# Two-layer graph network: attention aggregation, then message passing over sorted edges

A Trainium2 kernel in Tile, and a series of changes to it. Each change is traced through the code, then its result is given.

Layer 0 computes per-node features and logs per-edge messages to DRAM; a second phase sums them and writes `x1d` and the projected rows `pd`. Layer 1 then walks the edges in steps of up to two 128-edge tiles, seven steps to a full group of `GT = 14` tiles. For a step, GpSimd gathers rows of `pd`, VectorE builds the one-hot `oT`, TensorE forms `qp`, `stage_b` adds and rectifies the message in the gathered tile, and `stage_c` sums it by destination into the PSUM tile `agg`. The `Side` object spreads each group's follow-on work (`finish`, `prep`) and the one `check` over later steps through `pump` and `end`. Tile derives the semaphores from the reads and writes, and the slots of each tag bound how far the stages can run ahead.

## The inputs

The reference program's inputs, by name, type and shape:

~~~text
x: float32 [12500, 256]
src: int32 [200000]
dst: int32 [200000]
edge_weight: float32 [200000]
L0_gnn_W: float32 [2, 4, 256, 32]
L0_gnn_b: float32 [2, 4, 32]
L0_gnn_att: float32 [1, 4, 64]
L0_gnn_scale: float32 [2, 4, 32]
L0_gnn_offset: float32 [2, 4, 32]
L1_gnn_W_msg: float32 [512, 256]
L1_gnn_b_msg: float32 [256]
L1_gnn_W_upd: float32 [512, 256]
L1_gnn_b_upd: float32 [256]
L1_gnn_gamma: float32 [256]
L1_gnn_beta: float32 [256]
~~~

## The kernel

This version passes the check below. Parts that the changes do not touch are left out, as marked.

~~~python
from collections import defaultdict, deque
from contextlib import ExitStack
import concourse.bass as bass
import concourse.tile as tile
from concourse import mybir
from concourse._compat import with_exitstack
import concourse._compat as _compat
def _warn_once_fixed(msg, *args, **kwargs):
    kwargs.pop("level", None)
_compat.warn_once_per_call_stack = _warn_once_fixed
_compat.log.warn_once_per_call_stack = _warn_once_fixed
FT = mybir.dt.float32
FR = mybir.dt.float32r
BF = mybir.dt.bfloat16
I32 = mybir.dt.int32
AF = mybir.ActivationFunctionType
OP = mybir.AluOpType
AX = mybir.AxisListType
P = 128
D = 256
HD = 128
H = 4
GT = 14
NR = 16
RW = 4
MW = HD + H + 2
CAPR = 608
CZ = 128
TG = 256
AT = {
# ... lines 31 to 47 left out
BIG = 4096.0
MAGIC = 1.5 * 2.0 ** 23
GC = 8
BB = 4
EPS_H = 1e-9
EPS_N = 1e-5
class Side:
    def __init__(self):
        self.due = defaultdict(deque)
        self.step = None
    def add(self, step, *pieces):
        for f in pieces:
            if f is not None:
                self.due[step].append(f)
    def begin(self, step):
        for k in sorted(k for k in self.due if k < step):
            self.run(k)
        self.step = step
    def pump(self):
        q = self.due.get(self.step)
        if q:
            q.popleft()()
# ... lines 70 to 73 left out
    def end(self):
        self.run(self.step)
    def drain(self):
        for k in sorted(self.due):
            self.run(k)
# ... lines 79 to 98 left out
):
    nc = tc.nc
    N = x.shape[0]
    E = src.shape[0]
    NB = -(-N // P)
    NT = -(-E // P)
    GE = GT * P
    NG = -(-E // GE)
    ROWS = NB * P
    ntile = [min(GT, NT - g * GT) for g in range(NG)]
    def nrows(t):
        return min(P, E - t * P)
    eng = mybir.EngineType
# ... lines 112 to 114 left out
    consts = ctx.enter_context(tc.tile_pool(name="consts", bufs=1))
    dram = ctx.enter_context(tc.tile_pool(name="dram", bufs=1, space=bass.MemoryType.DRAM))
    NBX = NB + 1
    NBE = NBX + NBX % 2
    GR = P * NR // RW
    log = dram.tile([NB * CAPR + (NG + 1) * GR, RW * MW], FT, name="log")
    reld = dram.tile([NG, P * NR], BF, name="reld")
    x1d = dram.tile([ROWS, D], FT, name="x1d")
    pd = dram.tile([ROWS, D], FT, name="pd")
    yd = dram.tile([ROWS, D], FT, name="yd")
    def bcast_row(ap1d, n):
        return ap1d.rearrange("(o n) -> o n", o=1).to_broadcast([P, n])
    srcf = consts.tile([P, NT], FT, name="srcf")
    rel = consts.tile([P, NT], FT, name="rel")
    srci = srcf.bitcast(I32)
    basei = consts.tile([1, NG], I32, name="basei")
    baseB = consts.tile([P, NG], FT, name="baseB")
    baseP = consts.tile([P, NG], FT, name="baseP")
    dcol = consts.tile([P, NG], FT, name="dcol")
    atts = consts.tile([P, NB, H], FT, name="atts")
    dpj = consts.tile([P, P], FT, name="dpj")
    ident = consts.tile([P, P], FT, name="ident")
    tri = consts.tile([P, P], FT, name="tri")
    iotac = consts.tile([P, P], FT, name="iotac")
    pcol = consts.tile([P, 1], FT, name="pcol")
    ones = consts.tile([P, P], FT, name="ones")
    epsh = consts.tile([P, 1], FT, name="epsh")
    epsn = consts.tile([P, 1], FT, name="epsn")
    pos = consts.tile([NBX, 1], FT, name="pos")
    mx = consts.tile([NBX, 1], FT, name="mx")
    over = consts.tile([NBX, 1], FT, name="over")
# ... lines 146 to 157 left out
    w0s = consts.tile([P, 2, 8, 32], FT, name="w0s")
    b0b = consts.tile([P, D], FT, name="b0b")
    atb = consts.tile([P, 2, H, 32], FT, name="atb")
    scb = consts.tile([P, D], FT, name="scb")
    ofb = consts.tile([P, D], FT, name="ofb")
    mvs = consts.tile([P, NB, 2], FT, name="mvs")
    rsd = consts.tile([P, NB], FT, name="rsd")
    nmr = consts.tile([P, NB], FT, name="nmr")
# ... lines 166 to 172 left out
    def load_norm_consts():
        nc.scalar.dma_start(scb, bcast_row(sc0.rearrange("o h k -> (o h k)"), D))
        nc.scalar.dma_start(ofb, bcast_row(of0.rearrange("o h k -> (o h k)"), D))
    def base_reg(g):
        return nc.sync.value_load(basei[0:1, g:g + 1], min_val=0, max_val=N - P)
    with ExitStack() as l0:
        dcp = l0.enter_context(tc.tile_pool(name="dcp", bufs=1))
        meta = l0.enter_context(tc.tile_pool(name="meta", bufs=2))
        xin = l0.enter_context(tc.tile_pool(name="xin", bufs=4))
        feat = l0.enter_context(tc.tile_pool(name="feat", bufs=2))
        srt = l0.enter_context(tc.tile_pool(name="srt", bufs=2))
        msgp = l0.enter_context(tc.tile_pool(name="msgp", bufs=3))
        ps = l0.enter_context(tc.tile_pool(name="ps0", bufs=2, space=bass.MemoryType.PSUM))
        iotaw = dcp.tile([P, GR], FT, name="iotaw")
        iotab = dcp.tile([P, GT, NBX], BF, name="iotab")
        iotaq = dcp.tile([P, P, GT], BF, name="iotaq")
        iotar = dcp.tile([P, GT, NR], BF, name="iotar")
        later = dcp.tile([P, GT, GT, GC], BF, name="later")
        ones3 = dcp.tile([3, P], BF, name="ones3")
        bias3 = dcp.tile([3, D], BF, name="bias3")
        identb = dcp.tile([P, P], BF, name="identb")
        identr = dcp.tile([P, P], FR, name="identr")
        identk = dcp.tile([P, P], BF, name="identk")
        lessb = dcp.tile([P, P], BF, name="lessb")
        onesb = dcp.tile([P, 1], BF, name="onesb")
        less = dcp.tile([P, P], FT, name="less")
        less4 = dcp.tile([P, P], FT, name="less4")
        step = dcp.tile([P, P], FT, name="step")
        pcol1 = dcp.tile([P, 1], FT, name="pcol1")
        roww = dcp.tile([P, RW], FT, name="roww")
        begun = dcp.tile([NBX, NG], FT, name="begun")
        nbig = dcp.tile([P, 1], FT, name="nbig")
        nc.vector.memset(nbig, -BIG)
        quart = dcp.tile([P, 1], FT, name="quart")
        capc = dcp.tile([P, 1], FT, name="capc")
        mid = dcp.tile([NBX, 1], FT, name="mid")
        GZ = NG // 2
# ... lines 210 to 232 left out
        brow = dcp.tile([1, NG], I32, name="brow")
        bf = dcp.tile([1, NG], FT, name="bf")
        topc = dcp.tile([1, NG], FT, name="topc")
# ... lines 236 to 247 left out
        TC = GC * GT
# ... lines 249 to 253 left out
        def meta_load(c):
            t0, nt, full = meta_span(c)
            raw[c] = []
            for i, ap in enumerate((src, dst, ew)):
                r = meta.tile([P, P], ap.dtype, name=f"mr{i}", bufs=1)
# ... lines 259 to 266 left out
        def meta_tasks(c):
            t0, nt, full = meta_span(c)
            st = {}
            def cast(i):
                def f():
                    st["c", i] = meta.tile([P, P], FT, name=f"mf{i}", bufs=1)
                    nc.vector.tensor_copy(st["c", i][:nt], raw[c][i][:nt])
                return f
            def column(i):
                def f():
                    st["pt", i] = ps.tile([P, 512], FT, name="tp", bufs=1)
                    nc.tensor.transpose(st["pt", i][:, :nt], (st["c", i] if i < 2 else raw[c][i])[:nt], ident[:nt, :nt])
                return f
            def keep(i):
                def f():
                    if i == 2:
                        st["adj"] = meta.tile([P, TC], FT, name="adj", bufs=1)
                    to = (srcf[:, t0:t0 + nt], rel[:, t0:t0 + nt], None if i < 2 else st["adj"][:, :nt])[i]
                    nc.scalar.copy(to, st["pt", i][:, :nt])
                return f
            def block():
                blk[c] = meta.tile([P, TC], BF, name="blk")
                em[c] = meta.tile([P, TC, 5], BF, name="em")
# ... lines 290 to 292 left out
                s = st["s"] = meta.tile([P, TC], I32, name="mi", bufs=1)
# ... lines 294 to 301 left out
            def high():
                nc.scalar.copy(em[c][:, :nt, 2], st["adj"][:, :nt])
            def rest():
                nc.vector.tensor_tensor(st["adj"][:, :nt], st["adj"][:, :nt], em[c][:, :nt, 2], op=OP.subtract)
            def mid():
                nc.scalar.copy(em[c][:, :nt, 3], st["adj"][:, :nt])
            def low():
                nc.vector.tensor_tensor(em[c][:, :nt, 4], st["adj"][:, :nt], em[c][:, :nt, 3], op=OP.subtract)
# ... lines 310 to 323 left out
            def turn():
                st["b"] = meta.tile([P, GT, GC], BF, name="bt", bufs=1)
                nc.vector.tensor_copy(st["b"], blk[c].rearrange("p (g t) -> p t g", t=GT))
            def pairs():
                e = st["e"] = meta.tile([P, GT, GT, GC], BF, name="e", bufs=1)
                nc.vector.tensor_tensor(e, st["b"][:, None].to_broadcast([P, GT, GT, GC]),
                                        st["b"][:, :, None].to_broadcast([P, GT, GT, GC]), op=OP.is_equal)
            def mask():
                nc.vector.tensor_tensor(st["e"], st["e"], later, op=OP.mult)
            def count():
# ... lines 334 to 338 left out
                twin[c] = meta.tile([P, GT, GC], FT, name="twin")
# ... lines 340 to 345 left out
        xb = {}
        F3 = {}
        def load_group(g):
            if g < NG:
                b = base_reg(g) if g else 0
                xw[g] = xin.tile([P, D], FT, name="xw")
                nc.sync.dma_start(xw[g], x[bass.ds(b, P), :])
            if g < NB:
                xb[g] = xin.tile([P, D], FT, name="xb")
                n = min(P, N - g * P)
                if n < P:
                    nc.vector.memset(xb[g], 0.0)
                nc.sync.dma_start(xb[g][:n], x[g * P:g * P + n, :])
        def feat_tasks(g):
            ww, bb = g < NG, g < NB
            o0, o1 = (0 if bb else 1), (2 if ww else 1)
            lo, hi = o0 * HD, o1 * HD
            st = {}
            def flat(t):
                return t[:, lo:hi]
            def heads(t):
                return t[:, lo:hi].rearrange("p (a k) -> p a k", k=32)
            def transposes():
                tp = ps.tile([P, 512], FT, name="tp", bufs=1)
# ... lines 370 to 376 left out
            def keep():
                xT = feat.tile([P, 4, P], FT, name="xT")
                a, z = (0 if ww else 2), (4 if bb else 2)
                nc.scalar.copy(xT[:, a:z].rearrange("p c q -> p (c q)"), st["tp"][:, a * P:z * P])
                st["xT"] = xT
            def offsets():
                st["y"] = feat.tile([P, D], FT, name="y", bufs=3)
                nc.vector.tensor_tensor(st["y"], xb[g], ofb, op=OP.add)
            def project():
                fp = bank[g][:, 0:D] if ww else ps.tile([P, 512], FT, name="fs")[:, 0:D]
                nc.tensor.matmul(fp[:, lo:hi], ones3, bias3[:, lo:hi], start=True, stop=False)
                for o in range(o0, o1):
                    for c in range(2):
                        nc.tensor.matmul(
                            fp[:, o * HD:(o + 1) * HD], st["xT"][:, (2 + c) if o == 0 else c, :],
                            w0s[:, c, o * 4:(o + 1) * 4, :].rearrange("p a k -> p (a k)"),
                            start=False, stop=(o == o1 - 1 and c == 1))
                st["fp"] = fp
            def relu():
                st["R"] = feat.tile([P, D], FT, name="R")
                nc.scalar.activation(flat(st["R"]), st["fp"][:, lo:hi], AF.Relu)
            def att_mult():
                st["tm"] = feat.tile([P, D], FT, name="tm")
                nc.vector.tensor_tensor(flat(st["tm"]), flat(st["R"]),
                                        atb.rearrange("p o h k -> p (o h k)")[:, lo:hi], op=OP.mult)
            def mean_sum():
                st["m"] = feat.tile([P, 2 * H], FT, name="m")
                nc.vector.tensor_reduce(st["m"][:, o0 * H:o1 * H], heads(st["R"]), AX.X, OP.add)
            def att_sum():
                st["a"] = feat.tile([P, 2 * H], FT, name="a")
                nc.vector.tensor_reduce(st["a"][:, o0 * H:o1 * H], heads(st["tm"]), AX.X, OP.add)
            def centre():
                st["F"] = F3[g] = feat.tile([P, D + H], FT, name="F", bufs=4)
# ... lines 410 to 413 left out
            def leaky_n():
                a = st["a"][:, H:2 * H]
                nc.vector.scalar_tensor_tensor(st["F"][:, D:D + H], a, 0.2, a, op0=OP.mult, op1=OP.max)
            def leaky_s():
                a = st["a"][:, 0:H]
                nc.vector.scalar_tensor_tensor(atts[:, g, :], a, 0.2, a, op0=OP.mult, op1=OP.max)
            def square():
                st["q"] = feat.tile([P, HD], FT, name="q")
                nc.scalar.activation(st["q"], st["F"][:, 0:HD], AF.Square)
            def var():
                st["v"] = feat.tile([P, H], FT, name="v")
                nc.vector.tensor_reduce(st["v"], st["q"].rearrange("p (h k) -> p h k", h=H), AX.X, OP.add)
            def root():
                nc.scalar.activation(st["v"], st["v"], AF.Sqrt, bias=epsh, scale=1.0 / 32)
            def rstd():
                nc.vector.reciprocal(st["v"], st["v"])
            def norm():
                c = st["F"][:, 0:HD].rearrange("p (h k) -> p h k", h=H)
                nc.vector.tensor_tensor(c, c, st["v"][:, :, None].to_broadcast([P, H, 32]), op=OP.mult)
            def scale():
                c = st["F"][:, 0:HD]
                nc.vector.tensor_tensor(c, c, scb[:, 0:HD], op=OP.mult)
            def put():
                nc.vector.tensor_tensor(st["y"][:, 0:HD], st["y"][:, 0:HD], st["F"][:, 0:HD], op=OP.add)
            def out_y():
                nc.sync.dma_start(yd[g * P:(g + 1) * P, :], st["y"])
            w = lambda f: f if ww else None
            k = lambda f: f if bb else None
            return dict(transposes=transposes, keep=keep, project=project, relu=relu, offsets=k(offsets),
                        att_mult=att_mult, mean_sum=mean_sum, att_sum=att_sum, centre=centre, leaky_n=w(leaky_n),
                        leaky_s=k(leaky_s), square=k(square), var=k(var), root=k(root), rstd=k(rstd),
                        norm=k(norm), scale=k(scale), put=k(put), out_y=k(out_y))
        scatters, zeros = [], []
        zero = dcp.tile([P, RW * MW], FT, name="zero")
# ... lines 448 to 454 left out
        def sort_tasks(g):
# ... lines 456 to 458 left out
            CH = [(0, 5), (5, 5), (10, 4)]
            def small(name, w=1, dt=FT, bufs=2, p=NBX):
                st[name] = srt.tile([p, w], dt, name=name, bufs=bufs)
                return st[name]
            def widen(k):
                def f():
                    if k == 0:
                        st["bx"] = srt.tile([P, GT, NBX], BF, name="bx")
                    h, t = GT // 2, j * GT + k * GT // 2
                    nc.scalar.copy(st["bx"][:, k * h:(k + 1) * h],
                                   blk[c][:, t:t + h, None].to_broadcast([P, h, NBX]))
                return f
            def hot():
                st["A"] = srt.tile([P, GT, NBX], BF, name="A", bufs=3)
                nc.vector.tensor_tensor(st["A"], iotab, st["bx"], op=OP.is_equal)
            def halves():
                A = st["A"]
                C = srt.tile([P, 7, NBX], BF, name="C")
                nc.vector.tensor_tensor(C, A[:, 0:7], A[:, 7:14], op=OP.add)
                st["C"] = [C[:, i] for i in range(7)]
            def ranks():
                bank[g] = ps.tile([P, 512], FT, name="fs")
# ... lines 481 to 484 left out
            def quarter():
                nc.scalar.activation(small("rows"), st["sm"][:NBX, 0:1], AF.Identity, bias=quart[:NBX], scale=1.0 / RW)
            def rows():
                r = st["rows"]
                nc.vector.tensor_scalar(r, r, MAGIC, -MAGIC, op0=OP.add, op1=OP.add)
            def begins():
                r = st["rows"]
                nc.tensor.matmul(st["sm"][:NBX, 1:2], less[:NBX, :NBX], r, start=True, stop=True)
                nc.tensor.matmul(st["V"], r.to_broadcast([NBX, P]), less4[:NBX, :NBE],
                                 start=True, stop=False)
                for i, v in enumerate(st["C"]):
                    nc.tensor.matmul(st["V"][:, :NBX], lessb, v, start=False, stop=(i == 6))
            def keep_begins():
                st["b0"] = begun[:, g:g + 1]
                nc.scalar.copy(st["b0"], st["sm"][:NBX, 1:2])
            def keep_v():
                nc.scalar.copy(small("v", NBE, FR, p=P), st["V"])
# ... lines 502 to 506 left out
            def reach():
                nc.vector.tensor_scalar(small("Z", GR, BF), iotaw[:NBX], st["b0"], None, op0=OP.is_ge)
            def place_mm(i):
                def f():
                    a, n = CH[i]
                    wp = st["w", i] = ps.tile([P, 512], FT, name="wp")
                    o = wp[:, :n * NBE].rearrange("p (t b) -> p t b", b=NBE)
                    nc.tensor.matmul(o, identr, st["v"][:, None, :].to_broadcast([P, n, NBE]),
                                     start=True, stop=False)
                    nc.tensor.matmul(o[:, :, :NBX], identk, st["A"][:, a:a + n],
                                     start=False, stop=True)
                return f
            def steps():
                nc.tensor.matmul(st["sm"][:NBX, 2:3], step[:NBX, :NBX], st["dl"], start=True, stop=True)
            def steps_keep():
                nc.scalar.copy(small("dh", 1, BF), st["sm"][:NBX, 2:3])
            def steps_low():
                nc.vector.tensor_tensor(small("dw", 1, BF), st["sm"][:NBX, 2:3], st["dh"], op=OP.subtract)
# ... lines 525 to 529 left out
            def index():
                nc.vector.tensor_tensor(small("ix", RW, I32, bufs=4, p=P), st["sm"][:, 4:4 + RW], roww, op=OP.add)
            def place_pick(t):
                def f():
                    i, k = divmod(t, 5)
                    if t == 0:
                        small("sl", GT, p=P)
                    nc.scalar.activation(small("junk", NBX, BF, p=P), st["w", i][:, k * NBE:k * NBE + NBX], AF.Relu,
                                         bias=nbig, accum_out=st["sl"][:, t:t + 1])
# ... lines 539 to 545 left out
            def hot_r():
                st["rh"] = srt.tile([P, GT, NR], BF, name="rh")
                nc.vector.tensor_tensor(st["rh"], iotar, st["r"][:, :, None].to_broadcast([P, GT, NR]),
                                        op=OP.is_equal)
            def goods():
                st["mv"] = srt.tile([P, GT, NR, 5], BF, name="mv")
                nc.vector.tensor_tensor(st["mv"], st["rh"][:, :, :, None].to_broadcast([P, GT, NR, 5]),
                                        em[c][:, tl, None, :].to_broadcast([P, GT, NR, 5]), op=OP.mult)
            def hot_q():
                st["qh"] = srt.tile([P, P, GT], BF, name="qh")
# ... lines 556 to 563 left out
            def rel_keep():
                nc.scalar.copy(small("rs", NR, BF, p=P), st["go"][:, :, 0])
            def rel_turn():
                st["tp"] = ps.tile([P, 512], FT, name="tp", bufs=1)
                nc.tensor.matmul(st["tp"][:NR, :P], st["rs"], identb, start=True, stop=True)
            def rel_row():
                nc.scalar.copy(small("rT", P, BF, p=NR), st["tp"][:NR, :P])
            def extras():
                m = st["m"] = msgp.tile([P, NR, MW], FT, name="m")
                nc.vector.tensor_copy(m[:, :, MW - 2], st["go"][:, :, 1])
                nc.vector.tensor_reduce(m[:, :, MW - 1], st["go"][:, :, 2:5], AX.X, OP.add)
            def rel_out():
                nc.sync.dma_start(reld[g].rearrange("(r p) -> r p", p=P), st["rT"])
            def rel_in():
                st["rr"] = srt.tile([P, P * NR], BF, name="rr")
                nc.sync.dma_start(st["rr"], bcast_row(reld[g], P * NR))
            def hot_n():
                oT = srt.tile([P, P * NR], FT, name="oT")
                nc.vector.tensor_scalar(oT, st["rr"], pcol1, None, op0=OP.is_equal)
                st["oT"] = oT.rearrange("p (r q) -> p r q", q=P)
            def message(i):
                def f():
                    r0, n = 3 * i, min(3, NR - 3 * i)
                    mp = st["mp", i] = ps.tile([P, 512], FT, name="mp", bufs=3)
                    for r in range(n):
                        nc.tensor.matmul(mp[:, r * (HD + H):(r + 1) * (HD + H)], st["oT"][:, r0 + r],
                                         F3[g][:, HD:], start=True, stop=True)
                return f
            def evict(i):
                def f():
                    r0, n = 3 * i, min(3, NR - 3 * i)
                    nc.scalar.copy(st["m"][:, r0:r0 + n, 0:HD + H],
                                   st.pop(("mp", i))[:, :n * (HD + H)].rearrange("p (r w) -> p r w", r=n))
                return f
            def scatter(k):
                def f():
                    ins = nc.gpsimd.indirect_dma_start(
                        out=log[:, :], out_offset=bass.IndirectOffsetOnAxis(ap=st["ix"][:, k:k + 1], axis=0),
                        in_=st["m"][:, k * RW:(k + 1) * RW].rearrange("p r w -> p (r w)"), in_offset=None).ins
                    tc.declare_no_dep(ins, group="log", reason="no two rows are the same")
                    tc.declare_no_dep(ins, group="zero", reason="other rows")
                    tc.add_to_no_dep_group("log", ins)
                    scatters.append(ins)
                    for p in zeros[-16:] if g >= GZ else zeros[:nz0] if g < 2 else []:
                        tc.add_manual_dep(ins, p.name, sync_dep, reason="the rows left over are zero")
# ... lines 609 to 628 left out
        bp = ps.tile([P, 512], FT, name="fs")
# ... lines 630 to 635 left out
        parts = [dcp.tile([3, D], BF, name=f"b{k}") for k in range(3)]
        left = dcp.tile([3, D], FT, name="bl")
# ... lines 638 to 647 left out
        def put_in(at, name, f):
            if f is not None:
                work[at + AT[name]].append(f)
# ... lines 651 to 669 left out
        lim = dcp.tile([P, 1], FT, name="lim")
        bad2 = dcp.tile([P, 1], FT, name="bad2")
# ... lines 672 to 685 left out
    late = ctx.enter_context(tc.tile_pool(name="late", bufs=1))
    bmb = late.tile([P, D], FT, name="bmb")
    wms = late.tile([P, 4, D], FT, name="wms")
    wmc = late.tile([P, 2, D], FT, name="wmc")
    xin = ctx.enter_context(tc.tile_pool(name="xin1", bufs=8))
    wk = ctx.enter_context(tc.tile_pool(name="wk", bufs=2))
# ... lines 692 to 694 left out
    Q = {}
# ... lines 696 to 698 left out
    def load_group(g):
        breg[g] = base_reg(g)
        xw[g] = xin.tile([P, D], FT, name="xw")
        nc.sync.dma_start(xw[g], x1d[bass.ds(breg[g], P), :])
    def prep(g, ps, b1, b2=1):
        st = {}
        c = [slice(0, P), slice(P, D)]
        def transposes():
            tp = ps.tile([P, D], FT, name="tp", bufs=b1)
            for i in range(2):
                nc.tensor.transpose(tp[:, c[i]], xw[g][:, c[i]], ident)
            st["tp"] = tp
        def keep():
            xT = wk.tile([P, D], FT, name="xT", bufs=4)
            nc.scalar.copy(xT, st["tp"])
            Q[g] = {"xT": xT}
        def mm0():
            st["qp"] = ps.tile([P, D], FT, name="qm", bufs=b2)
            nc.tensor.matmul(st["qp"], Q[g]["xT"][:, c[0]], wms[:, 2, :], start=True, stop=False)
        def mm1():
            nc.tensor.matmul(st["qp"], Q[g]["xT"][:, c[1]], wms[:, 3, :], start=False, stop=True)
        def bias():
            st["qf"] = wk.tile([P, D], FT, name="qf", bufs=1)
            nc.vector.tensor_tensor(st["qf"], st["qp"], bmb, op=OP.add)
        def high():
            st["qh"] = wk.tile([P, D], FR, name="qh", bufs=3)
            nc.vector.tensor_copy(st["qh"], st["qf"])
        def low():
            ql = wk.tile([P, D], FR, name="ql", bufs=3)
            nc.vector.tensor_tensor(ql, st["qf"], st["qh"].bitcast(FT), op=OP.subtract)
            Q[g]["hl"] = (st["qh"], ql)
        def add(work, s):
            work.add(s, transposes)
            work.add(s + 1, keep)
            work.add(s + 2, mm0)
            work.add(s + 3, mm1)
            work.add(s + 4, bias)
            work.add(s + 5, high, low)
        return add
    with ExitStack() as bar:
        lgp = bar.enter_context(tc.tile_pool(name="lgp", bufs=12))
        bw = bar.enter_context(tc.tile_pool(name="bw", bufs=2))
        ps = bar.enter_context(tc.tile_pool(name="ps1", bufs=2, space=bass.MemoryType.PSUM))
        iotap = ps.tile([P, P], FT, name="iotap", bufs=1)
# ... lines 743 to 750 left out
        S = {}
        nc.vector.tensor_copy(srci, srcf)
        owner = {b + i: (q, i, n) for q, (b, n) in enumerate(spans) for i in range(n)}
        SL = (CAPR - P) * RW // P
        PART = [(0, RW)] + [(a, min(RW, SL - a)) for a in range(0, SL, RW)]
        NK = len(PART)
        slots = log[:, :].rearrange("r (s w) -> (r s) w", w=MW)
        lg, oh2, sums = {}, {}, {}
        def log_load(b, k):
            a, n = PART[k]
            lg[b, k] = lgp.tile([P, 2, RW, MW], FT, name="lg")
# ... lines 762 to 767 left out
            if b == 0:
                for p in scatters[-32:]:
                    tc.add_manual_dep(ins, p.name, sync_dep, reason="all rows are in the log")
        def log_hot(b, k):
# ... lines 772 to 776 left out
            o = oh2[b, k] = lgp.tile([P, RW, P], FT, name="o2", bufs=4)
# ... lines 778 to 780 left out
        def log_sum(b, k):
            t, o, n = lg.pop((b, k)), oh2.pop((b, k)), PART[k][1]
            if k == 0:
                sums[b] = ps.tile([P, D], FT, name="sum", bufs=2)
# ... lines 785 to 787 left out
        def log_keep(b):
            q, i, n = owner[b]
            if i == 0:
                S[q] = bw.tile([P, BB, D], FT, name="S")
            nc.scalar.copy(S[q][:, i], sums.pop(b))
        bs = {}
        def heads_a(q):
            b, n = spans[q]
            A = bw.tile([P, BB, HD], FT, name="A")
# ... lines 797 to 805 left out
        def heads_b(q):
            b, n = spans[q]
            v = bw.tile([P, BB * H], FT, name="v")
# ... lines 809 to 821 left out
        def heads_d(q):
            b, n = spans[q]
            A = bs[q]["A"]
# ... lines 825 to 828 left out
        def stats(q):
            b, n = spans[q]
            bst = bw.tile([P, BB, 6], FT, name="bst")
# ... lines 832 to 835 left out
        def root(q):
            b, n = spans[q]
            nc.scalar.activation(rsd[:, b:b + n], mvs[:, b:b + n, 1], AF.Sqrt, bias=epsn, scale=1.0)
        def rstd(q):
            b, n = spans[q]
            nc.vector.reciprocal(rsd[:, b:b + n], rsd[:, b:b + n])
# ... lines 842 to 846 left out
        def proj_t(b):
            q, i, n = owner[b]
            pps[b] = ps.tile([P, D], FT, name="tp")
            for c in range(2):
                nc.tensor.transpose(pps[b][:, c * P:(c + 1) * P], ys[q][:, i, c * P:(c + 1) * P], ident)
        def proj_k(b):
            xTs[b] = bw.tile([P, D], FT, name="xT", bufs=4)
            nc.scalar.copy(xTs[b], pps.pop(b))
        def proj_m(b):
            pps[b] = ps.tile([P, D], FT, name="qm", bufs=3)
# ... lines 857 to 859 left out
        def proj_s(b):
            t = bw.tile([P, D], FT, name="pt", bufs=6)
            nc.scalar.activation(t, pps.pop(b), AF.Copy, scale=rsd[:, b:b + 1])
            nc.scalar.dma_start(pd[b * P:(b + 1) * P, :], t)
        def store_x1(b):
            q, i, n = owner[b]
            t = bw.tile([P, D], FT, name="x1b", bufs=4)
# ... lines 867 to 869 left out
        def load_y(q):
            b, n = spans[q]
            ys[q] = bw.tile([P, BB, D], FT, name="y", bufs=3)
            nc.sync.dma_start(ys[q][:, :n], yd[b * P:(b + n) * P, :].rearrange("(b p) w -> p b w", p=P))
        def centre_proj():
            cs = ps.tile([P, D], FT, name="tp")
# ... lines 876 to 881 left out
        LA = 9
# ... lines 883 to 913 left out
    flag = consts.tile([1, 1], I32, name="flag")
    last1 = ctx.enter_context(tc.tile_pool(name="last1", bufs=1))
    wus = last1.tile([P, 4, D], FT, name="wus")
    bub = last1.tile([P, D], FT, name="bub")
    gab = last1.tile([P, D], FT, name="gab")
    beb = last1.tile([P, D], FT, name="beb")
# ... lines 920 to 922 left out
    with ExitStack() as l1:
        fin = l1.enter_context(tc.tile_pool(name="fin", bufs=2))
        gat = l1.enter_context(tc.tile_pool(name="gat", bufs=8))
        oh = l1.enter_context(tc.tile_pool(name="oh1", bufs=3))
        ps = l1.enter_context(tc.tile_pool(name="ps2", bufs=2, space=bass.MemoryType.PSUM))
        def finish(g):
            st = {}
            c = [slice(0, P), slice(P, D)]
            def total():
                aggs[g] = fin.tile([P, D], FT, name="ag")
                nc.scalar.copy(aggs[g], agg.pop(g))
            def shift():
                if g + 1 < NG:
                    se = fin.tile([P, P], FT, name="se")
                    nc.vector.tensor_scalar(se, dpj, dcol[:, g:g + 1], None, op0=OP.is_equal)
                    Q[g]["se"] = se
            def transposes():
                tp = ps.tile([P, D], FT, name="tp", bufs=1)
# ... lines 941 to 943 left out
            def keep():
                st["aT"] = fin.tile([P, D], FT, name="aT")
                nc.scalar.copy(st["aT"], st["tp"])
            def upd(i):
                def f():
                    if i == 0:
                        st["up"] = ps.tile([P, D], FT, name="up", bufs=1)
                    a = Q[g]["xT"] if i < 2 else st["aT"]
                    nc.tensor.matmul(st["up"], a[:, c[i % 2]], wus[:, i, :], start=(i == 0), stop=(i == 3))
                return f
            def bias():
                st["h"] = fin.tile([P, D], FT, name="h", bufs=3)
                nc.vector.tensor_tensor(st["h"], st["up"], bub, op=OP.add)
            def relu():
                nc.scalar.activation(st["h"], st["h"], AF.Relu)
            def stats():
                st["bst"] = fin.tile([P, 6], FT, name="bst", bufs=4)
                nc.vector.bn_stats(st["bst"], st["h"])
            def aggr():
                st["mv"] = fin.tile([P, 2], FT, name="mv", bufs=4)
                st["rs"] = fin.tile([P, 1], FT, name="rs", bufs=4)
                nc.vector.bn_aggr(st["mv"], st["bst"])
            def root():
                nc.scalar.activation(st["rs"], st["mv"][:, 1:2], AF.Sqrt, bias=epsn, scale=1.0)
            def recip():
                nc.vector.reciprocal(st["rs"], st["rs"])
                st["nm"] = fin.tile([P, 1], FT, name="nm", bufs=4)
                nc.vector.scalar_tensor_tensor(st["nm"], st["mv"][:, 0:1], -1.0, st["rs"],
                                               op0=OP.mult, op1=OP.mult)
            def apply(name):
                def f():
                    nm = st["nm"]
                    y = st["h"] if name == "h" else fin.tile([P, D], FT, name=name)
                    nc.scalar.activation(y, st["h"], AF.Identity, bias=nm, scale=st["rs"])
                    st[name] = y
                return f
            def elem(b, op):
                return lambda: nc.vector.tensor_tensor(st["h"], st["h"], b, op=op)
            def store():
                nc.sync.dma_start(out[bass.ds(breg[g], P), :], st["o"])
            def add(work, s):
                rate = {NG - 2: 0.7, NG - 1: 0.5}.get(g, 1.0)
                at = lambda k: s + int(k * rate)
                work.add(at(1), total, shift)
                work.add(at(3), transposes)
                work.add(at(4), keep)
                for i in range(4):
                    work.add(at(4 + i), upd(i))
                for k, f in enumerate((bias, relu, stats, aggr, root, recip, apply("h"), elem(gab, OP.mult),
                                       elem(beb, OP.add), elem(xw[g], OP.add), stats, aggr, root, recip,
                                       apply("o"), store)):
                    work.add(at(8 + k), f)
            return add
        def check(work, s):
            one = lambda n, w: wk.tile([P, w], FT, name=n, bufs=1)
            bad, ext = one("bad", 5), one("ext", 6)
            tail, nf = E % P, E // P
            views = [(dcol, P, 128.0)]
            if nf:
                views.append((rel[:, :nf], P, 127.0))
            if tail:
                views.append((rel[:tail, nf:NT], tail, 127.0))
            def clear():
                nc.vector.memset(ext, 0.0)
                nc.vector.memset(bad, 0.0)
            def extreme(i, k):
                v, r, top = views[i]
                return lambda: nc.vector.tensor_reduce(ext[:r, 2 * i + k:2 * i + k + 1], v, AX.X, (OP.max, OP.min)[k])
            def low(i):
                v, r, top = views[i]
                e = ext[:r, 2 * i + 1:2 * i + 2]
                return lambda: nc.vector.tensor_single_scalar(e, e, -0.5, op=OP.is_lt)
            def both(i):
                v, r, top = views[i]
                return lambda: nc.vector.scalar_tensor_tensor(
                    bad[:r, i:i + 1], ext[:r, 2 * i:2 * i + 1], top + 0.5, ext[:r, 2 * i + 1:2 * i + 2],
                    op0=OP.is_gt, op1=OP.add)
            def rows():
                nc.vector.tensor_copy(bad[:NBX, 3:4], over)
            def total():
                nc.vector.tensor_reduce(bad[:, 4:5], bad[:, 0:4], AX.X, OP.add)
            def gather_up():
                pf = ps.tile([P, D], FT, name="tp", bufs=1)
                nc.tensor.matmul(pf[0:1, 0:1], bad[:, 4:5], ones[:, 0:1], start=True, stop=True)
                nc.vector.tensor_single_scalar(flag, pf[0:1, 0:1], 0.5, op=OP.is_gt)
            parts = [clear]
            for i in range(len(views)):
                parts += [extreme(i, 0), extreme(i, 1), low(i), both(i)]
            for k, f in enumerate(parts + [rows, total, gather_up]):
                work.add(s + 2 * k, f)
        steps = []
        first = {}
        npair = GT // 2
        for g in range(NG):
            first[g] = len(steps)
            for j in range(0, ntile[g], 2):
                steps.append((g, j, min(2, ntile[g] - j), j // 2))
        last = len(steps)
        gb = {}
        st = {}
        def gather(s):
            g, j, n, k = steps[s]
            gb[s] = gat.tile([P, 2, D], FT, name="gb")
            for i in range(n):
                t = g * GT + j + i
                r = nrows(t)
                nc.gpsimd.indirect_dma_start(
                    out=gb[s][:r, i], out_offset=None, in_=pd[:, :],
                    in_offset=bass.IndirectOffsetOnAxis(ap=srci[:r, t:t + 1], axis=0))
        def full(s):
            g, j, n, k = steps[s]
            return n == 2 and nrows(g * GT + j + 1) == P
        work = Side()
        drow = {}
        def stage_row(s):
            g, j, n, k = steps[s]
            e0 = (g * GT + j) * P
            w = min(n * P, E - e0)
            drow[s] = oh.tile([P, 2 * P], I32, name="dr", bufs=5)
            nc.sync.dma_start(drow[s][:, :w], bcast_row(dst[e0:e0 + w], w))
        oTs = {}
        def stage_t(s):
            g, j, n, k = steps[s]
            nr = sum(nrows(g * GT + j + i) for i in range(n))
            oTs[s] = oh.tile([P, 2 * P], FR, name="oT")
            nc.vector.tensor_scalar(oTs[s][:, :nr], drow.pop(s)[:, :nr], baseP[:, g:g + 1], None,
                                    op0=OP.is_equal)
            work.pump()
        def stage_a(s):
            g, j, n, k = steps[s]
            t0 = g * GT + j
            o = oh.tile([P, 2, P], FT, name="o", bufs=4)
            oT = oTs.pop(s)
            qp = ps.tile([P, 2, D], FT, name="qp", bufs=3)
            for i in range(n):
                r = nrows(t0 + i)
                for k, q in enumerate(Q[g]["hl"]):
                    nc.tensor.matmul(qp[:r, i], oT[:, i * P:i * P + r], q, start=(k == 0), stop=(k == 1))
            work.pump()
            if full(s):
                if s % 2:
                    nc.vector.tensor_tensor(o, iotac[:, None, :].to_broadcast([P, 2, P]),
                                            rel[:, t0:t0 + 2, None].to_broadcast([P, 2, P]), op=OP.is_equal)
                else:
                    for i in range(n):
                        nc.scalar.activation(o[:, i], iotac, AF.Square, bias=rel[:, t0 + i:t0 + i + 1], scale=-1.0)
                    nc.scalar.activation(o, o, AF.Relu, bias=ones[:, 0:1], scale=-1.0)
            else:
                for i in range(n):
                    r = nrows(t0 + i)
                    nc.vector.tensor_scalar(o[:r, i], iotac[:r], rel[:r, t0 + i:t0 + i + 1], None, op0=OP.is_equal)
            work.pump()
            st[s] = (o, qp)
        def stage_b(s):
            g, j, n, k = steps[s]
            o, qp = st[s]
            z = gb[s]
            if full(s):
                nc.vector.tensor_tensor(z, qp, z, op=OP.add)
                work.pump()
                nc.scalar.activation(z, z, AF.Relu)
            else:
                for i in range(n):
                    r = nrows(g * GT + j + i)
                    nc.vector.tensor_tensor(z[:r, i], qp[:r, i], z[:r, i], op=OP.add)
                    nc.scalar.activation(z[:r, i], z[:r, i], AF.Relu)
            work.pump()
        def stage_c(s):
            g, j, n, k = steps[s]
            o, qp = st.pop(s)
            z = gb.pop(s)
            if j == 0:
                agg[g] = ps.tile([P, D], FT, name="agg")
            for i in range(n):
                r = nrows(g * GT + j + i)
                lastmm = g == 0 and j + i == ntile[g] - 1
                nc.tensor.matmul(agg[g], o[:r, i], z[:r, i], start=(j == 0 and i == 0), stop=lastmm)
            work.pump()
            if j + n == ntile[g]:
                if g > 0:
                    nc.tensor.matmul(agg[g], Q[g - 1]["se"], aggs[g - 1], start=False, stop=True)
                finish(g)(work, s + 2)
                if g + 3 < NG:
                    prep(g + 3, ps, 1)(work, s + 2)
                if g + 4 < NG:
                    work.add(s + 5, lambda g=g: load_group(g + 4))
        check(work, last // 3)
        GA = 4
        for s in range(min(GA, last)):
            gather(s)
        for s in range(min(4, last)):
            stage_row(s)
        if NG > 3:
            load_group(3)
        if NG > 2:
            prep(2, ps, 1)(work, 0)
        stage_t(0)
        for s in range(last + 2):
            work.begin(s)
            if s + 4 < last:
                stage_row(s + 4)
            if s + 1 < last:
                stage_t(s + 1)
            if s < last:
                stage_a(s)
            if 1 <= s <= last:
                stage_b(s - 1)
                if s - 1 + GA < last:
                    gather(s - 1 + GA)
            if s >= 2:
                stage_c(s - 2)
# ... lines 1155 to 1158 left out
    with tc.If(rv > 0):
        slow_path(tc, x, src, dst, ew, out, dict(
            w0=w0s.rearrange("p c a k -> p c (a k)"), b0=b0b, att=atb.rearrange("p o h k -> p (o h k)"),
            sc=scb, of=ofb, wm=wms, bm=bmb, wu=wus, bu=bub, ga=gab, be=beb, ident=ident, tri=tri,
            pcol=pcol, epsh=epsh, epsn=epsn))
def slow_path(tc, x, src, dst, ew, out, c):
    nc = tc.nc
    N, E = x.shape[0], src.shape[0]
    rn = max(r for r in range(1, P + 1) if N % r == 0)
    re = max(r for r in range(1, P + 1) if E % r == 0)
    with ExitStack() as ctx:
        dram = ctx.enter_context(tc.tile_pool(name="sdram", bufs=1, space=bass.MemoryType.DRAM))
        sb = ctx.enter_context(tc.tile_pool(name="ssb", bufs=1))
        ps = ctx.enter_context(tc.tile_pool(name="sps", bufs=1, space=bass.MemoryType.PSUM))
        table = lambda name, w, extra=0: dram.tile([N + extra, w], FT, name=name)
        gt, st, yt, at = table("s_g", D), table("s_sum", D, P), table("s_y", D), table("s_att", H)
        x1t, pt, qt, aggt = table("s_x1", D), table("s_p", D), table("s_q", D), table("s_agg", D, P)
        zero = sb.tile([P, D], FT, name="szero")
        dump = sb.tile([P, 1], FT, name="sdump")
# ... lines 1178 to 1181 left out
        def tile_(r, w, name, dt=FT):
            return sb.tile([r, w], dt, name=name)
        def heads(t):
            return t.rearrange("p (h k) -> p h k", k=32)
        def per_head(v, r, n):
            return v[:, :, None].to_broadcast([r, n, 32])
        def transposed(t, r, name):
            tT = sb.tile([P, 2, r], FT, name=name)
            for i in range(2):
                tp = ps.tile([P, r], FT, name="stp")
                nc.tensor.transpose(tp, t[:, i * P:(i + 1) * P], c["ident"][:r, :r])
                nc.scalar.copy(tT[:, i, :], tp)
            return tT
        def product(parts, r, name):
            acc = ps.tile([r, D], FT, name="smm")
            for i, (tT, w) in enumerate(parts):
                nc.tensor.matmul(acc, tT, w, start=(i == 0), stop=(i == len(parts) - 1))
            return acc
        def rsqrt(v, r, eps, scale):
            nc.scalar.activation(v, v, AF.Sqrt, bias=eps[:r], scale=scale)
            nc.vector.reciprocal(v, v)
        def centred(t, r, n, name):
# ... lines 1204 to 1206 left out
            nc.vector.tensor_single_scalar(m, m, 1.0 / 32, op=OP.mult)
            nc.vector.tensor_tensor(heads(o), heads(t), per_head(m, r, n), op=OP.subtract)
            return o
        def head_norm(t, r, scale, name):
            q = tile_(r, HD, name + "q")
            v = tile_(r, H, name + "v")
# ... lines 1213 to 1215 left out
            nc.vector.tensor_tensor(heads(t), heads(t), per_head(v, r, H), op=OP.mult)
            nc.vector.tensor_tensor(t, t, scale, op=OP.mult)
        def norm(t, r, name):
            bst, mv, o = tile_(r, 6, name + "s"), tile_(r, 2, name + "a"), tile_(r, D, name)
            nc.vector.bn_stats(bst, t)
            nc.vector.bn_aggr(mv, bst)
            rsqrt(mv[:, 1:2], r, c["epsn"], 1.0)
            nc.vector.tensor_scalar(o, t, mv[:, 0:1], mv[:, 1:2], op0=OP.subtract, op1=OP.mult)
            return o
        def column(ap, i, r, name, dt):
# ... lines 1226 to 1233 left out
        def add_rows(tab, ap, i, idx, vals, r):
            row = sb.tile([r, r], I32, name="srow")
# ... lines 1236 to 1241 left out
            acc = ps.tile([r, D], FT, name="sacc")
# ... lines 1243 to 1320 left out
_INS = ["x", "src", "dst", "edge_weight", "L0_gnn_W", "L0_gnn_b", "L0_gnn_att", "L0_gnn_scale",
        "L0_gnn_offset", "L1_gnn_W_msg", "L1_gnn_b_msg", "L1_gnn_W_upd", "L1_gnn_b_upd",
        "L1_gnn_gamma", "L1_gnn_beta"]
def kernel(**inputs):
# ... lines 1325 to 1331 left out
    for name in _INS:
        a = _np.ascontiguousarray(inputs[name])
        arrays[f"in_{name}_dram"] = a
        args.append(nc.dram_tensor(f"in_{name}_dram", a.shape, _mybir.dt.from_np(a.dtype), kind="ExternalInput").ap())
    shape = inputs["x"].shape
    args.append(nc.dram_tensor("out_0_dram", shape, _mybir.dt.float32, kind="ExternalOutput").ap())
# ... lines 1338 to 1342 left out
~~~

## The check

Each version is built for the chip and then run in the instruction-level simulator with its race detector on. The run must end, and the outputs must be finite and agree with the reference within bounds. A version can fail by a data race (a PSUM bank conflict among them), a semaphore race, a deadlock, NaN or inf, wrong values, a read of memory that it has not written, or a refusal by the build. The simulator fills memory that was never written with NaN and refuses most reads of bytes that still belong to an earlier tile. Tile gives a tile its slot at its first write; tiles of one tag take their slots in the order in which the code first writes them, while other ready work may be reordered; a deadlock over slots is found when the kernel is built.

## Change 1, to the kernel above

~~~diff
--- before.py
+++ after.py
@@ -1101,7 +1101,22 @@
             if full(s):
                 nc.vector.tensor_tensor(z, qp, z, op=OP.add)
                 work.pump()
-                nc.scalar.activation(z, z, AF.Relu)
+                zh[s] = gat.tile([P, 2, D], FR, name="zh", bufs=4)
+                nc.scalar.activation(zh[s], z, AF.Relu)
+            else:
+                zh[s] = gat.tile([P, 2, D], FR, name="zh", bufs=4)
+                for i in range(n):
+                    r = nrows(g * GT + j + i)
+                    nc.vector.tensor_tensor(z[:r, i], qp[:r, i], z[:r, i], op=OP.add)
+                    nc.scalar.activation(zh[s][:r, i], z[:r, i], AF.Relu)
+            work.pump()
+        zh = {}
+        def stage_l(s):
+            g, j, n, k = steps[s]
+            z = gb[s]
+            hf, zr = zh[s].bitcast(FT), z.bitcast(FR)
+            if full(s):
+                nc.vector.scalar_tensor_tensor(zr, z, 0.0, hf, op0=OP.max, op1=OP.subtract)
             else:
                 for i in range(n):
                     r = nrows(g * GT + j + i)
~~~

The change makes `stage_b` write the rectified message to a new float32r tile `zh` and adds a function `stage_l`, leaving `stage_c` and the main loop as they are. Two things are to be checked: whether the tile that `stage_c` takes from `gb` holds the rectified message when it is multiplied, and whether the four slots of `zh` are freed in time for later steps.

`stage_b` first runs `nc.vector.tensor_tensor(z, qp, z, op=OP.add)`, so the `gb` tile holds the plain sum of `qp` and the gathered row. The rectifying line is now `nc.scalar.activation(zh[s], z, AF.Relu)`: it reads `z` and puts the rectified value in `zh[s]`. The partial-tile branch does the same, row range by row range. `stage_l` is defined, but the only stages that the loop calls are `stage_row`, `stage_t`, `stage_a`, `stage_b` and `stage_c`, so nothing in `stage_l` runs.

`stage_c` still takes `z = gb.pop(s)` and multiplies it by `o`. That tile was never rectified, so negative entries enter `agg[g]`. Two messages of -3 and 2 to one node add up to -1 where the sum should be 2. The later `relu` acts on `h` after the update product and cannot undo this.

The four `zh` slots are accessed only by the activations that write them. Each slot is free once its tile's activations are done, so nothing blocks. The kernel runs to its end with finite but wrong aggregates.

Verdict: it gives wrong values.

Result: the version gave wrong values.

~~~text
output 0 (12500, 256): relative error 6.789e-01 (under 2e-2 is asked for); farthest at (1432, 33): -2.2185959815979004 for 3.3235905170440674
~~~

## Change 2, to the kernel above

~~~diff
--- before.py
+++ after.py
@@ -1072,7 +1072,7 @@
         def stage_a(s):
             g, j, n, k = steps[s]
             t0 = g * GT + j
-            o = oh.tile([P, 2, P], FT, name="o", bufs=4)
+            o = oh.tile([P, 2, P], FR, name="o", bufs=5)
             oT = oTs.pop(s)
             qp = ps.tile([P, 2, D], FT, name="qp", bufs=3)
             for i in range(n):
@@ -1085,9 +1085,10 @@
                     nc.vector.tensor_tensor(o, iotac[:, None, :].to_broadcast([P, 2, P]),
                                             rel[:, t0:t0 + 2, None].to_broadcast([P, 2, P]), op=OP.is_equal)
                 else:
+                    of = oh.tile([P, 2, P], FT, name="of", bufs=2)
                     for i in range(n):
-                        nc.scalar.activation(o[:, i], iotac, AF.Square, bias=rel[:, t0 + i:t0 + i + 1], scale=-1.0)
-                    nc.scalar.activation(o, o, AF.Relu, bias=ones[:, 0:1], scale=-1.0)
+                        nc.scalar.activation(of[:, i], iotac, AF.Square, bias=rel[:, t0 + i:t0 + i + 1], scale=-1.0)
+                    nc.scalar.activation(o, of, AF.Relu, bias=ones[:, 0:1], scale=-1.0)
             else:
                 for i in range(n):
                     r = nrows(t0 + i)
@@ -1101,17 +1102,33 @@
             if full(s):
                 nc.vector.tensor_tensor(z, qp, z, op=OP.add)
                 work.pump()
-                nc.scalar.activation(z, z, AF.Relu)
+                zh[s] = gat.tile([P, 2, D], FR, name="zh", bufs=4)
+                nc.scalar.activation(zh[s], z, AF.Relu)
+            else:
+                zh[s] = gat.tile([P, 2, D], FR, name="zh", bufs=4)
+                for i in range(n):
+                    r = nrows(g * GT + j + i)
+                    nc.vector.tensor_tensor(z[:r, i], qp[:r, i], z[:r, i], op=OP.add)
+                    nc.scalar.activation(zh[s][:r, i], z[:r, i], AF.Relu)
+            work.pump()
+        zh, zl = {}, {}
+        def stage_l(s):
+            g, j, n, k = steps[s]
+            z = gb[s]
+            hf = zh[s].bitcast(FT)
+            zr = zl[s] = gat.tile([P, 2, D], FR, name="zl", bufs=3)
+            if full(s):
+                nc.vector.scalar_tensor_tensor(zr, z, 0.0, hf, op0=OP.max, op1=OP.subtract)
             else:
                 for i in range(n):
                     r = nrows(g * GT + j + i)
-                    nc.vector.tensor_tensor(z[:r, i], qp[:r, i], z[:r, i], op=OP.add)
-                    nc.scalar.activation(z[:r, i], z[:r, i], AF.Relu)
+                    nc.vector.scalar_tensor_tensor(zr[:r, i], z[:r, i], 0.0, hf[:r, i], op0=OP.max, op1=OP.subtract)
             work.pump()
         def stage_c(s):
             g, j, n, k = steps[s]
             o, qp = st.pop(s)
-            z = gb.pop(s)
+            gb.pop(s)
+            h, z = zh.pop(s), zl.pop(s)
             if j == 0:
                 agg[g] = ps.tile([P, D], FT, name="agg")
             for i in range(n):
@@ -1122,12 +1139,12 @@
             if j + n == ntile[g]:
                 if g > 0:
                     nc.tensor.matmul(agg[g], Q[g - 1]["se"], aggs[g - 1], start=False, stop=True)
-                finish(g)(work, s + 2)
+                finish(g)(work, s + 3)
                 if g + 3 < NG:
-                    prep(g + 3, ps, 1)(work, s + 2)
+                    prep(g + 3, ps, 1)(work, s + 3)
                 if g + 4 < NG:
-                    work.add(s + 5, lambda g=g: load_group(g + 4))
-        check(work, last // 3)
+                    work.add(s + 6, lambda g=g: load_group(g + 4))
+        check(work, last // 3 + 1)
         GA = 4
         for s in range(min(GA, last)):
             gather(s)
@@ -1138,7 +1155,7 @@
         if NG > 2:
             prep(2, ps, 1)(work, 0)
         stage_t(0)
-        for s in range(last + 2):
+        for s in range(last + 3):
             work.begin(s)
             if s + 4 < last:
                 stage_row(s + 4)
@@ -1150,8 +1167,10 @@
                 stage_b(s - 1)
                 if s - 1 + GA < last:
                     gather(s - 1 + GA)
-            if s >= 2:
-                stage_c(s - 2)
+            if 2 <= s <= last + 1:
+                stage_l(s - 2)
+            if s >= 3:
+                stage_c(s - 3)
             work.end()
         work.drain()
     fast.close()
~~~

The change adds `stage_l`, which stores a float32r remainder in `zl` beside the high part in `zh`, makes `o` float32r, and moves `stage_c`, its follow-on work and `check` one step later. Two things are to be checked: whether the matmuls of `stage_c` add the whole rectified message into `agg`, and whether `gather_up` can take the single `tp` slot at its new step.

`stage_b` stores max(z, 0) in float32r in `zh[s]`. `stage_l` stores in `zl[s]` the same max(z, 0) minus `hf`, which is `zh[s]` read as float32. `stage_c` fetches both with `h, z = zh.pop(s), zl.pop(s)`, so the name `z` now stands for the remainder. Its only matmul over edges is `nc.tensor.matmul(agg[g], o[:r, i], z[:r, i], start=(j == 0 and i == 0), stop=lastmm)`. No instruction there reads `h`.

Each message therefore enters `agg[g]` only as the difference between its value and its own float32r form. The carry through `Q[g - 1]["se"]` and `aggs[g - 1]` adds more of the same remainders. `total` copies that sum into `aggs[g]` as the group's aggregate, so the high part of every message is lost.

`gather_up` writes and reads its `tp` tile within one call. The `prep` and `finish` that `stage_c` queues start at `s + 3` instead of `s + 2`, and `check` starts at `last // 3 + 1` instead of `last // 3`. The order of uses of that slot is unchanged; the fault is in the sums alone.

Verdict: it gives wrong values.

Result: the version gave wrong values.

~~~text
output 0 (12500, 256): relative error 9.615e-01 (under 2e-2 is asked for); farthest at (11752, 33): -0.9051046967506409 for 6.62591028213501
~~~

## Change 3, to the kernel above

~~~diff
--- before.py
+++ after.py
@@ -1072,7 +1072,7 @@
         def stage_a(s):
             g, j, n, k = steps[s]
             t0 = g * GT + j
-            o = oh.tile([P, 2, P], FT, name="o", bufs=4)
+            o = oh.tile([P, 2, P], FR, name="o", bufs=5)
             oT = oTs.pop(s)
             qp = ps.tile([P, 2, D], FT, name="qp", bufs=3)
             for i in range(n):
@@ -1085,9 +1085,10 @@
                     nc.vector.tensor_tensor(o, iotac[:, None, :].to_broadcast([P, 2, P]),
                                             rel[:, t0:t0 + 2, None].to_broadcast([P, 2, P]), op=OP.is_equal)
                 else:
+                    of = oh.tile([P, 2, P], FT, name="of", bufs=2)
                     for i in range(n):
-                        nc.scalar.activation(o[:, i], iotac, AF.Square, bias=rel[:, t0 + i:t0 + i + 1], scale=-1.0)
-                    nc.scalar.activation(o, o, AF.Relu, bias=ones[:, 0:1], scale=-1.0)
+                        nc.scalar.activation(of[:, i], iotac, AF.Square, bias=rel[:, t0 + i:t0 + i + 1], scale=-1.0)
+                    nc.scalar.activation(o, of, AF.Relu, bias=ones[:, 0:1], scale=-1.0)
             else:
                 for i in range(n):
                     r = nrows(t0 + i)
@@ -1101,33 +1102,50 @@
             if full(s):
                 nc.vector.tensor_tensor(z, qp, z, op=OP.add)
                 work.pump()
-                nc.scalar.activation(z, z, AF.Relu)
+                zh[s] = gat.tile([P, 2, D], FR, name="zh", bufs=4)
+                nc.scalar.activation(zh[s], z, AF.Relu)
+            else:
+                zh[s] = gat.tile([P, 2, D], FR, name="zh", bufs=4)
+                for i in range(n):
+                    r = nrows(g * GT + j + i)
+                    nc.vector.tensor_tensor(z[:r, i], qp[:r, i], z[:r, i], op=OP.add)
+                    nc.scalar.activation(zh[s][:r, i], z[:r, i], AF.Relu)
+            work.pump()
+        zh, zl = {}, {}
+        def stage_l(s):
+            g, j, n, k = steps[s]
+            z = gb[s]
+            hf = zh[s].bitcast(FT)
+            zr = zl[s] = gat.tile([P, 2, D], FR, name="zl", bufs=3)
+            if full(s):
+                nc.vector.scalar_tensor_tensor(zr, z, 0.0, hf, op0=OP.max, op1=OP.subtract)
             else:
                 for i in range(n):
                     r = nrows(g * GT + j + i)
-                    nc.vector.tensor_tensor(z[:r, i], qp[:r, i], z[:r, i], op=OP.add)
-                    nc.scalar.activation(z[:r, i], z[:r, i], AF.Relu)
+                    nc.vector.scalar_tensor_tensor(zr[:r, i], z[:r, i], 0.0, hf[:r, i], op0=OP.max, op1=OP.subtract)
             work.pump()
         def stage_c(s):
             g, j, n, k = steps[s]
             o, qp = st.pop(s)
-            z = gb.pop(s)
+            gb.pop(s)
+            h, z = zh.pop(s), zl.pop(s)
             if j == 0:
                 agg[g] = ps.tile([P, D], FT, name="agg")
             for i in range(n):
                 r = nrows(g * GT + j + i)
                 lastmm = g == 0 and j + i == ntile[g] - 1
-                nc.tensor.matmul(agg[g], o[:r, i], z[:r, i], start=(j == 0 and i == 0), stop=lastmm)
+                nc.tensor.matmul(agg[g], o[:r, i], h[:r, i], start=(j == 0 and i == 0), stop=False)
+                nc.tensor.matmul(agg[g], o[:r, i], z[:r, i], start=False, stop=lastmm)
             work.pump()
             if j + n == ntile[g]:
                 if g > 0:
                     nc.tensor.matmul(agg[g], Q[g - 1]["se"], aggs[g - 1], start=False, stop=True)
-                finish(g)(work, s + 2)
+                finish(g)(work, s + 3)
                 if g + 3 < NG:
-                    prep(g + 3, ps, 1)(work, s + 2)
+                    prep(g + 3, ps, 1)(work, s + 3)
                 if g + 4 < NG:
-                    work.add(s + 5, lambda g=g: load_group(g + 4))
-        check(work, last // 3)
+                    work.add(s + 6, lambda g=g: load_group(g + 4))
+        check(work, last // 3 + 1)
         GA = 4
         for s in range(min(GA, last)):
             gather(s)
@@ -1138,7 +1156,7 @@
         if NG > 2:
             prep(2, ps, 1)(work, 0)
         stage_t(0)
-        for s in range(last + 2):
+        for s in range(last + 3):
             work.begin(s)
             if s + 4 < last:
                 stage_row(s + 4)
@@ -1150,8 +1168,10 @@
                 stage_b(s - 1)
                 if s - 1 + GA < last:
                     gather(s - 1 + GA)
-            if s >= 2:
-                stage_c(s - 2)
+            if 2 <= s <= last + 1:
+                stage_l(s - 2)
+            if s >= 3:
+                stage_c(s - 3)
             work.end()
         work.drain()
     fast.close()
~~~

The change splits each rectified message into float32r tiles `zh` and `zl`, multiplies both by a float32r `o`, and moves `stage_c`, its follow-on work and `check` one step later. Two things are to be checked: whether `gather_up` can take the single `tp` slot at its new step, and whether the slots of `o`, `zh`, `zl` and `gb` cover the longer lag to `stage_c`.

`gather_up` writes `tp` with one matmul and reads it with `tensor_single_scalar` in the same call. `prep` writes `tp` at its start step and reads it one step later; `finish` does so at `at(3)` and `at(4)`. Both now start at `s + 3` instead of `s + 2`, and `check` starts at `last // 3 + 1` instead of `last // 3`. `check` is still called before the loop, so `gather_up` keeps its place in its step's deque. Only `prep(2, ps, 1)(work, 0)` stays put, and it closes at step 1. Every distance around `gather_up` is that of the kernel above, so the slot passes on in the same order.

In pass s + 3, `stage_a(s + 3)` precedes `stage_c(s)`: four `o` tiles of five slots. There `stage_b(s + 2)` makes three `zh` of four, and `stage_l(s + 1)` two `zl` of three. In pass s + 2, `gather(s + 5)` precedes `stage_l(s)`, the last reader of `gb[s]`: six of eight.

All writers of `o`, `zh` and `zl` write float32r, and `stage_c` adds `h` and then `z`, both parts of the message. `range(last + 3)` reaches `stage_c(last - 1)`.

Verdict: it passes the check.

Result: the version passed the check.
